# A change to a kernel

A Trainium2 kernel in Tile for eight cores. Each change is traced through the code before it is run; then its result is given, and at the end why.

## The inputs

From the reference program:

~~~python
kernel_name = 'mk_xattn_seq_d2_seqx_r2_90470f'
~~~

The reference program's inputs, by name, type and shape, before any split over the cores:

~~~text
x: bfloat16 [1, 4096, 512]
ctx_1024: bfloat16 [1, 3202, 512]
L0_xattn_W_q: bfloat16 [512, 128]
L0_xattn_W_k: bfloat16 [512, 128]
L0_xattn_W_v: bfloat16 [512, 128]
L0_xattn_W_o: bfloat16 [128, 512]
L0_xattn_w1: bfloat16 [512, 512]
L0_xattn_b1: bfloat16 [512]
L0_xattn_w2: bfloat16 [512, 512]
L0_xattn_b2: bfloat16 [512]
L1_xattn_Wq: bfloat16 [512, 512]
L1_xattn_Wkv: bfloat16 [1024, 512]
L1_xattn_Wo: bfloat16 [512, 512]
L1_xattn_bo: bfloat16 [512]
L1_xattn_ln_q_g: bfloat16 [512]
L1_xattn_ln_q_b: bfloat16 [512]
L1_xattn_ln_kv_g: bfloat16 [512]
L1_xattn_ln_kv_b: bfloat16 [512]
L1_xattn_W1: bfloat16 [2048, 512]
L1_xattn_b1: bfloat16 [2048]
L1_xattn_W2: bfloat16 [512, 2048]
L1_xattn_b2: bfloat16 [512]
~~~

## The kernel

This version passes the check below.

~~~python
import ml_dtypes
import numpy as np
from concourse import mybir
import concourse.bass as bass
A = mybir.AluOpType
F = mybir.ActivationFunctionType
dt = mybir.dt
BF, F32 = dt.bfloat16, dt.float32
GROUPS = [list(range(8))]
def input_shard_spec():
    e = ("core_a", "core_b", "hbm")
    return {
        "x": (None, e, None),
        "L1_xattn_Wkv": (e, None),
        "L0_xattn_w1": (e, None),
        "L0_xattn_w2": (e, None),
        "L1_xattn_Wq": (e, None),
        "L1_xattn_Wo": (e, None),
        "L1_xattn_W1": (e, None),
        "L1_xattn_W2": (None, e),
    }
def _consts():
    p = np.arange(128)
    c = {}
    c["ident"] = np.eye(128)
    c["even"] = ((p // 16) % 2 == 0)[:, None]
    c["odd"] = ((p // 16) % 2 == 1)[:, None]
    c["m0"] = p[:, None] // 16 == np.arange(8)[None, :]
    c["m1"] = np.stack(
        [(np.arange(16)[None, :] // 4 == g) & (p[:, None] // 32 == np.arange(16)[None, :] % 4) for g in range(4)], 1
    ).reshape(128, 64)
    c["vm"] = p[:, None] // 2 == np.arange(16)[None, :]
    off, cols, n = {}, [], 0
    for k, v in c.items():
        off[k] = (n, n + v.shape[1])
        n += v.shape[1]
        cols.append(v.astype(np.float32))
    return np.concatenate(cols, 1).astype(ml_dtypes.bfloat16), off
def kernel(tc, ins, outs):
    nc = tc.nc
    V, S, G, T = nc.vector, nc.scalar, nc.gpsimd, nc.tensor
    carr, coff = _consts()
    ctab = nc.inline_tensor(carr, name="const_table")
    pid = nc.sync.partition_id()
    stack = []
    def pool(**kw):
        c = tc.psum_pool(**kw) if kw.pop("psum", False) else tc.sbuf_pool(**kw)
        p = c.__enter__()
        stack.append(c)
        return p
    def close():
        stack.pop().__exit__(None, None, None)
    kp = pool(name="keep", bufs=1)
    ptp = pool(name="pp", bufs=4)
    tp = pool(name="t4", bufs=1)
    sp = pool(name="ps", bufs=2, psum=True)
    ap_ = pool(name="pa", bufs=1, psum=True)
    mp = pool(name="pm", bufs=1, psum=True)
    gp0 = pool(name="gat0", bufs=1)
    gp = pool(name="gat1", bufs=1)
    early = pool(name="early", bufs=1)
    ctx, x = ins["ctx_1024"], ins["x"]
    c_own = early.tile([128, 4, 512], BF, name="c_own")
    nc.sync.dma_start(
        out=c_own[:, 0:3, :], in_=ctx[0, bass.ds(pid * 384, 384), :].rearrange("(t p) d -> p t d", p=128)
    )
    cst = kp.tile([128, carr.shape[1]], BF, name="cst")
    S.dma_start(out=cst[:], in_=ctab[:, :])
    cs = lambda k: cst[:, coff[k][0] : coff[k][1]]
    ident = cs("ident")
    S.dma_start(out=c_own[:, 3, :], in_=ctx[0, 3072:3200, :])
    w0 = kp.tile([128, 3, 4, 128], BF, name="w0")
    x0 = kp.tile([128, 4, 512], BF, name="x0")
    xload = lambda q: q.dma_start(out=x0[:], in_=x[0, :, :].rearrange("(t p) d -> p t d", p=128))
    ld = lambda q, i, k: q.dma_start(
        out=w0[:, i, :, :], in_=ins["L0_xattn_" + k][:, :].rearrange("(t p) o -> p t o", p=128)
    )
    ld(S, 0, "W_k")
    xload(S)
    c_tail = kp.tile([2, 512], BF, name="c_tail")
    ld(nc.sync, 1, "W_v")
    ld(nc.sync, 2, "W_q")
    nc.sync.dma_start(out=c_tail[:], in_=ctx[0, 3200:3202, :])
    wkvN = early.tile([128, 512], BF, name="wkvN")
    S.dma_start(out=wkvN[:], in_=ins["L1_xattn_Wkv"][:, :])
    w4N = early.tile([64, 4, 512], BF, name="w4N")
    for i, k in enumerate(("L0_xattn_w1", "L0_xattn_w2", "L1_xattn_Wq", "L1_xattn_Wo")):
        nc.sync.dma_start(out=w4N[:, i, :], in_=ins[k][:, :])
    W1N = early.tile([128, 2, 512], BF, name="W1N")
    nc.sync.dma_start(out=W1N[:], in_=ins["L1_xattn_W1"][:, :].rearrange("(t p) d -> p t d", p=128))
    W2N = early.tile([128, 4, 256], BF, name="W2N")
    nc.sync.dma_start(out=W2N[:], in_=ins["L1_xattn_W2"][:, :].rearrange("(t p) d -> p t d", p=128))
    vecs = kp.tile([36, 128], BF, name="vecs")
    r = 0
    voff = {}
    for k in ("L1_xattn_ln_kv_g", "L1_xattn_ln_kv_b", "L1_xattn_ln_q_g", "L1_xattn_ln_q_b", "L0_xattn_b1", "L1_xattn_b1"):
        n = ins[k].shape[0] // 128
        nc.sync.dma_start(out=vecs[r : r + n, :], in_=ins[k][:].rearrange("(t p) -> t p", p=128))
        voff[k] = r
        r += n
    rows = kp.tile([1, 3, 512], BF, name="rows")
    for i, k in enumerate(("L0_xattn_b2", "L1_xattn_bo", "L1_xattn_b2")):
        nc.sync.dma_start(out=rows[:, i, :], in_=ins[k][None, :])
    wo0 = kp.tile([128, 512], BF, name="wo0")
    nc.sync.dma_start(out=wo0[:], in_=ins["L0_xattn_W_o"][:, :])
    ones = kp.tile([1, 128], BF, name="ones")
    V.memset(ones[:], 1.0)
    neghalf = kp.tile([128, 4], F32, name="neghalf")
    V.memset(neghalf[:], -0.5)
    def ptile(dtype=F32):
        v = mp.tile([128, 512], F32, name="m", tag="m")[:]
        return v if dtype == F32 else v.bitcast(dtype)
    vec = kp.tile([128, 36], F32, name="vec")
    vv = lambda k, i: vec[:, voff[k] + i : voff[k] + i + 1]
    copy = V.tensor_copy
    def rows_T(src, n, fin):
        for i in range(0, 4, 2):
            p = ptile(BF)
            for j in range(2):
                for t in range(n):
                    o = (j * n + t) * 128
                    T.transpose(p[:, o : o + 128], src[:, t, (i + j) * 128 : (i + j + 1) * 128], ident)
                if n == 4 and j == 0:
                    yield 430
            fin(i, p[:, 0 : 2 * n * 128].rearrange("p (j c) -> p j c", j=2))
            yield -215 * n if n < 4 else -430
    def idle(n):
        for _ in range(n):
            yield None
    def chain(*gens):
        for g in gens:
            yield from g
    def run(gen):
        for _ in gen:
            pass
    def bcast(dst, src):
        with tc.collective(replica_groups=GROUPS, shared_outs=[dst], sems=1) as cc:
            (rv,) = cc.sems
            inc = cc.remote_dma_broadcast_einops(dst, src, remote_sem=rv, repeat="R p f -> S p R f")
            cc.wait_inc(rv, inc, acquire=[dst])
    def big():
        t = sp.tile([128, 3, 512], F32, name="s", tag="s")
        return t[:].rearrange("p a b -> p (a b)")
    cT = early.tile([128, 4, 514], BF, name="cT")
    L0N = 384 + 3 * 136
    own0 = kp.tile([128, L0N], BF, name="own0")
    rem0 = kp.tile([128, 128 + 136], BF, name="rem0")
    kt0 = kp.tile([128, 2], BF, name="kt0")
    xT = early.tile([128, 4, 512], BF, name="xT")
    qe = kp.tile([128, 2, 512], BF, name="qe")
    mk = kp.tile([128, 2], F32, name="mk")
    gat0 = gp0.tile([128, 8, L0N], BF, name="gat0")
    kb0 = kp.tile([128, 8, 2], BF, name="kb0")
    vb0 = kp.tile([16, 2, 4, 17], BF, name="vb0")
    rep = kp.tile([128, 4, 16, 2], BF, name="rep")
    reph = kp.tile([128, 4, 16, 2], BF, name="reph")
    vm = cs("vm")
    wkvO = early.tile([128, 512], BF, name="wkvO")
    wkvG = early.tile([128, 8, 512], BF, name="wkvG")
    wkG = lambda g, i: wkvG[:, g, i * 128 : (i + 1) * 128]
    wvG = lambda i: wkvG[:, 4:8, i * 128 : (i + 1) * 128]
    ov = own0[:, 384:].rearrange("p (t h d) -> p t h d", t=3, d=17)
    rv_ = rem0[:, 128:264].rearrange("p (h d) -> p h d", d=17)
    V.memset(ov[:, :, :, 16:17], 1.0)
    V.memset(rv_[:, :, 16:17], 1.0)
    def startT(src, dst, tail):
        p = big().bitcast(BF)
        for i in range(4):
            for t in range(4):
                T.transpose(p[:, i * 512 + t * 128 : i * 512 + (t + 1) * 128], src[:, t, i * 128 : (i + 1) * 128], ident)
        if tail is not None:
            for i in range(4):
                T.transpose(p[:, 2048 + i * 2 : 2050 + i * 2], tail[:, i * 128 : (i + 1) * 128], ident[0:2, 0:2])
            copy(dst[:, :, 512:514], p[:, 2048:2056].rearrange("p (i c) -> p i c", c=2))
        S.copy(dst[:, 0:2, 0:512], p[:, 0:1024].rearrange("p (i c) -> p i c", i=2))
        copy(dst[:, 2:4, 0:512], p[:, 1024:2048].rearrange("p (i c) -> p i c", i=2))
    with tc.manual_schedule(engines={mybir.EngineType.PE, mybir.EngineType.Activation, mybir.EngineType.DVE}):
        warmup = kp.tile([1, 1], F32, name="warmup")
        V.memset(warmup[:], 0.0)
        S.activation(warmup[:], warmup[:], F.Exp)
        copy(mk[:, 0:1], cs("even"))
        copy(mk[:, 1:2], cs("odd"))
        startT(c_own, cT, c_tail)
        p = big()
        for i in range(4):
            T.matmul(p[:, 0:512], w0[:, 0, i, :], cT[:, i, 0:512], start=(i == 0), stop=(i == 3))
        for t in range(4):
            for i in range(4):
                T.matmul(
                    p[:, 1024 + t * 128 : 1024 + (t + 1) * 128], cT[:, i, t * 128 : (t + 1) * 128], w0[:, 1, i, :],
                    start=(t == 0 and i == 0), stop=(i == 3), skip_group_check=True,
                )
        pv_ = p[:, 1024:1536].rearrange("p (t h d) -> p t h d", t=4, d=16)
        copy(own0[:, 0:384], p[:, 0:384])
        S.copy(ov[:, :, :, 0:16], pv_[:, 0:3])
        bcast(gat0[:], own0[:])
        for i in range(4):
            T.matmul(p[:, 512:514], w0[:, 0, i, :], cT[:, i, 512:514], start=(i == 0), stop=(i == 3))
        copy(rem0[:, 0:128], p[:, 384:512])
        S.copy(rv_[:, :, 0:16], pv_[:, 3])
        copy(kt0[:], p[:, 512:514])
        startT(x0, xT, None)
        p = big()
        for i in range(4):
            T.matmul(p[:, 0:512], w0[:, 2, i, :], xT[:, i, :], start=(i == 0), stop=(i == 3))
        for e in range(2):
            V.tensor_scalar(qe[:, e, :], p[:, 0:512], mk[:, e : e + 1], None, op0=A.mult)
        V.tensor_tensor(
            kb0[:], kt0[:].unsqueeze(1).to_broadcast([128, 8, 2]), cs("m0").unsqueeze(2).to_broadcast([128, 8, 2]), op=A.mult
        )
        copy(rep[:], cT[:, :, 512:514].unsqueeze(2).to_broadcast([128, 4, 16, 2]))
        p = ptile()
        for i in range(4):
            T.matmul(p[0:16, 0:128], rep[:, i, 0:8, :], w0[:, 1, i, :], start=(i == 0), stop=(i == 3))
        vm0 = vm[0:16, 0:8].rearrange("p (g e) -> p e g", e=2)
        pv0 = p[0:16, 0:128].rearrange("p (g e d) -> p e g d", e=2, d=16)
        for e in range(2):
            V.tensor_tensor(vb0[:, e, :, 0:16], pv0[:, e], vm0[:, e].unsqueeze(2).to_broadcast([16, 4, 16]), op=A.mult)
            copy(vb0[:, e, :, 16], vm0[:, e])
    w4O = kp.tile([128, 4, 4, 64], BF, name="w4O")
    w4G = kp.tile([128, 8, 1024], BF, name="w4G")
    w4C = kp.tile([128, 2, 4, 512], BF, name="w4C")
    w4L = lambda k, i, o: w4C[:, k // 2, i, o * 128 : (o + 1) * 128]
    w4R = lambda k, i: w4G[:, :, k * 256 + i * 64 : k * 256 + (i + 1) * 64]
    WO = kp.tile([128, 2048], BF, name="WO")
    def wshards():
        p = ptile(BF)
        for i in range(4):
            T.transpose(p[:, i * 128 : (i + 1) * 128], wkvN[:, i * 128 : (i + 1) * 128], ident)
        copy(wkvO[:], p[:, 0:512])
        bcast(wkvG[:], wkvO[:])
        yield -430
    def wshards2():
        p = ptile(BF)
        for k in range(4):
            for i in range(4):
                o = k * 256 + i * 64
                T.transpose(p[:, o : o + 64], w4N[:, k, i * 128 : (i + 1) * 128], ident[0:64, 0:64])
            if k < 3:
                yield 215
        copy(w4O[:], p[:, 0:1024].rearrange("p (k i o) -> p k i o", k=4, i=4))
        bcast(w4G[:], w4O[:].rearrange("p k i o -> p (k i o)"))
        yield -215
        for h in range(2):
            p = ptile(BF)
            for a in range(2):
                for b in range(4):
                    src = W1N[:, a, b * 128 : (b + 1) * 128] if h == 0 else W2N[:, b, a * 128 : (a + 1) * 128]
                    T.transpose(p[:, (a * 4 + b) * 128 : (a * 4 + b + 1) * 128], src, ident)
                if a == 0:
                    yield 430
            copy(WO[:, h * 1024 : (h + 1) * 1024], p[:, 0:1024])
            yield -430
    L1N = 4 * 384 + 3 * 528
    rem1 = kp.tile([128, 4 * 128 + 528], BF, name="rem1")
    gat1 = gp.tile([128, 8, L1N], BF, name="gat1")
    kb1 = kp.tile([128, 4, 16, 2], BF, name="kb1")
    vb1 = kp.tile([32, 16, 33], BF, name="vb1")
    def ln(src, np_, n, nm, dst):
        st = kp.tile([128, n, 6], F32, name=nm + "st")
        mv = kp.tile([128, n, 2], F32, name=nm + "mv")
        rs = kp.tile([128, n], F32, name=nm + "rs")
        for t in range(n):
            V.bn_stats(st[:np_, t, :], src[:np_, t, :])
            V.bn_aggr(mv[:np_, t, :], st[:np_, t, :])
        V.tensor_scalar(rs[:np_, :], mv[:np_, :, 1], 1e-5, None, op0=A.add)
        G.tensor_tensor(rs[:np_, :], rs[:np_, :], neghalf[:np_, 0:n], op=A.pow)
        for t in range(n):
            V.tensor_scalar(
                dst[:np_, t, :], src[:np_, t, :], mv[:np_, t, 0:1], rs[:np_, t : t + 1], op0=A.subtract, op1=A.mult
            )
    def affine(dst, i0, p, g, b):
        for j in range(2):
            V.tensor_scalar(dst[:, i0 + j], p[:, j], vv(g, i0 + j), vv(b, i0 + j), op0=A.mult, op1=A.add)
    def l1_kv():
        hT = early.tile([128, 4, 514], BF, name="hT")
        xh = early.tile([128, 4, 512], BF, name="xh")
        xht = kp.tile([2, 1, 512], BF, name="xht")
        own1 = early.tile([128, L1N], BF, name="own1")
        kt1 = kp.tile([128, 4, 2], BF, name="kt1")
        p = ptile(BF)
        T.transpose(p[:, 0:36], vecs[:], ident[0:36, 0:36])
        copy(vec[:], p[:, 0:36])
        yield from wshards()
        ln(c_own, 128, 4, "cx", xh)
        yield None
        ln(c_tail[:].rearrange("p (t d) -> p t d", t=1), 2, 1, "cy", xht)
        yield from idle(4)
        kvg, kvb = "L1_xattn_ln_kv_g", "L1_xattn_ln_kv_b"
        yield from rows_T(xh, 4, lambda i, p: affine(hT[:, :, 0:512], i, p, kvg, kvb))
        p = ptile(BF)
        for i in range(4):
            T.transpose(p[:, i * 2 : i * 2 + 2], xht[:, 0, i * 128 : (i + 1) * 128], ident[0:2, 0:2])
        for i in range(4):
            V.tensor_scalar(hT[:, i, 512:514], p[:, i * 2 : i * 2 + 2], vv(kvg, i), vv(kvb, i), op0=A.mult, op1=A.add)
        yield -200
        for g in range(4):
            p = ptile()
            for i in range(4):
                T.matmul(p, wkG(g, i), hT[:, i, 0:512], start=(i == 0), stop=(i == 3))
                if i < 3:
                    yield 427
            copy(own1[:, g * 384 : (g + 1) * 384], p[:, 0:384])
            copy(rem1[:, g * 128 : (g + 1) * 128], p[:, 384:512])
            yield -427
        for t in range(4):
            p = ptile()
            for i in range(4):
                T.matmul(p, hT[:, i, t * 128 : (t + 1) * 128], wvG(i), start=(i == 0), stop=(i == 3))
                if i < 3:
                    yield 427
            d = (own1[:, 1536 + t * 528 : 1536 + (t + 1) * 528] if t < 3 else rem1[:, 512:1040]).rearrange("p (h d) -> p h d", d=33)
            copy(d[:, :, 0:32], p.rearrange("p (h d) -> p h d", d=32))
            V.memset(d[:, :, 32:33], 1.0)
            if t == 2:
                bcast(gat1[:], own1[:])
            yield -427
        p = ptile()
        for g in range(4):
            for i in range(4):
                T.matmul(
                    p[:, 2 * g : 2 * g + 2], wkG(g, i), hT[:, i, 512:514],
                    start=(g == 0 and i == 0), stop=(i == 3), skip_group_check=True,
                )
        copy(kt1[:].rearrange("p g k -> p (g k)"), p[:, 0:8])
        yield -450
        for g in range(4):
            V.tensor_tensor(
                kb1[:, g], kt1[:, g].unsqueeze(1).to_broadcast([128, 16, 2]),
                cs("m1")[:, g * 16 : (g + 1) * 16].unsqueeze(2).to_broadcast([128, 16, 2]), op=A.mult,
            )
        copy(reph[:], hT[:, :, 512:514].unsqueeze(2).to_broadcast([128, 4, 16, 2]))
        yield None
        p = ptile()
        for i in range(4):
            T.matmul(p[0:32, 0:512], reph[:, i, :, :], wvG(i), start=(i == 0), stop=(i == 3))
            yield 427
        V.tensor_tensor(
            vb1[:, :, 0:32], p[0:32, 0:512].rearrange("p (h d) -> p h d", d=32),
            vm[0:32, :].unsqueeze(2).to_broadcast([32, 16, 32]), op=A.mult,
        )
        copy(vb1[:, :, 32], vm[0:32, :])
        yield None
        yield from wshards2()
        yield from idle(8)
        for k in range(2):
            copy(
                w4C[:, k].rearrange("p i (r o) -> p r i o", r=8),
                w4G[:, :, k * 512 : k * 512 + 256].rearrange("p r (i o) -> p r i o", i=4),
            )
            yield None
    pend = []
    accT = ap_.tile([128, 512], F32, name="acc")
    zz = kp.tile([128, 120], BF, name="zz")
    V.memset(accT[:], 0.0)
    V.memset(zz[:], 0.0)
    spare = accT[:, 136:256]
    ngroup = [0]
    def warm(cols):
        while cols > 30:
            T.matmul(spare, ident, zz[:], start=False, stop=False, skip_group_check=True)
            cols -= 120
    def drain(n):
        while len(pend) > n:
            f, a = pend.pop(0)
            f(*a)
    def attention(ng, qn, scale, kf, qf, vf, tail_q, tail_k, ntail, acc_init, acc_out, dv, misc, rate, skip, burst, dense, fin):
        ptl = ptp.tile([32, 256], BF, name="ptl", tag="ptl", bufs=2)
        Pr = ptp.tile([128, 4, 512], BF, name="Pr", tag="Pr", bufs=1)
        accs = {}
        w = 4 * (dv + 1)
        nq = qn // 128
        nk = 512 // qn
        last = 24 // nk * 4 - 1
        def start_group(g):
            h = ngroup[0] % 2 * 256
            ngroup[0] += 1
            a = accs[g] = accT[:, h : h + nq * w]
            for qt in range(nq):
                T.matmul(
                    a[:, qt * w : (qt + 1) * w], ptl[0:ntail, qt * 128 : (qt + 1) * 128], acc_init(g),
                    start=False, stop=False, skip_group_check=True,
                )
            for j in range(4):
                pv1(g, j, Pr[:, j, g * qn : (g + 1) * qn], vf(24, g, j), False)
        def pv1(g, j, P, vap, stop):
            for qt in range(nq):
                o = qt * w + j * (dv + 1)
                T.matmul(
                    accs[g][:, o : o + dv + 1], P[:, qt * 128 : (qt + 1) * 128], vap,
                    start=False, stop=stop, skip_group_check=True,
                )
        def end_group(g):
            a = accs[g].rearrange("p (q h d) -> p q h d", q=nq, d=dv + 1)
            rc = ptp.tile([128, 2, 4], F32, name="rc", tag="rc")
            V.reciprocal(rc[:, 0:nq], a[:, :, :, dv])
            for qt in range(nq):
                V.tensor_tensor(
                    acc_out(g, qt), a[:, qt, :, 0:dv], rc[:, qt].unsqueeze(2).to_broadcast([128, 4, dv]), op=A.mult
                )
            V.memset(accs[g], 0.0)
        def pv(ch, P):
            for b, (g, u, j) in enumerate(ch):
                if g not in accs:
                    start_group(g)
                fin = u == last
                for n in range(nk):
                    pv1(g, j, P[:, b, n * qn : (n + 1) * qn], vf((u // 4) * nk + n, g, j), fin and n == nk - 1)
                if fin:
                    end_group(g)
        credit = burst
        units = [(g, u, u % 4) for g in range(ng) for u in range(last + 1)]
        chunks = [None, None] + [units[i : i + 3] for i in range(0, len(units), 3)]
        for ci, ch in enumerate(chunks):
            st = sp.tile([128, 3, 512], F32, name="s", tag="s")
            if ci < 2:
                js = (0, 1, 2) if ci == 0 else (3,)
                for g in range(ng):
                    for b, j in enumerate(js):
                        T.matmul(st[:, b, g * qn : (g + 1) * qn], kf(24, g, j), qf(g, j), start=True, stop=True)
                if ci == 1:
                    for n, (kk, qq) in enumerate(zip(tail_k, tail_q)):
                        T.matmul(st[0:ntail, 1, 0:qn], kk, qq, start=(n == 0), stop=(n == len(tail_k) - 1))
                    S.activation(ptl[0:ntail, 0:qn], st[0:ntail, 1, 0:qn], F.Exp, scale=scale)
                S.activation(
                    Pr[:, js[0] : js[-1] + 1, 0 : ng * qn], st[:, 0 : len(js), 0 : ng * qn], F.Exp, scale=scale
                )
            else:
                for n in range(nk):
                    for b, (g, u, j) in enumerate(ch):
                        T.matmul(st[:, b, n * qn : (n + 1) * qn], kf((u // 4) * nk + n, g, j), qf(g, j), start=True, stop=True)
                P = ptp.tile([128, 3, 512], BF, name="P", tag="P")
                S.activation(P[:], st[:], F.Exp, scale=scale)
                pend.append((pv, (ch, P)))
                drain(2)
            used = 0
            if ci >= skip and rate:
                credit += rate
                while credit > 0:
                    c = next(misc, -1)
                    if c == -1:
                        credit = 0
                        break
                    if c is None:
                        break
                    credit -= abs(c)
                    used += abs(c)
                    if c < 0:
                        break
            warm(dense - 1.2 * used)
            if fin and ci == len(chunks) - 3:
                run(misc)
    v0 = lambda kt, e, g: (
        (gat0[:, kt // 3, 384 + (kt % 3) * 136 : 384 + (kt % 3 + 1) * 136] if kt < 24 else rem0[:, 128:264])
        .rearrange("p (g e d) -> p g e d", e=2, d=17)[:, g, e, :]
    )
    k0 = lambda kt, g: (
        gat0[32 * g : 32 * g + 32, kt // 3, (kt % 3) * 128 : (kt % 3 + 1) * 128] if kt < 24 else rem0[32 * g : 32 * g + 32, 0:128]
    )
    o0 = kp.tile([128, 4, 4, 2, 16], BF, name="o0")
    kb0f = kb0[:].rearrange("p h k -> p (h k)")
    def attn0(hf, misc, rate, skip, burst=0, fin=False):
        q = lambda e, lo, hi: qe[lo:hi, e, hf * 256 : (hf + 1) * 256]
        attention(
            2, 256, 0.25, lambda kt, e, g: k0(kt, g), lambda e, g: q(e, 32 * g, 32 * g + 32), v0,
            [q(0, 0, 128), q(1, 0, 128)], [kb0f, kb0f], 16,
            lambda e: vb0[:, e, :, :].rearrange("p g d -> p (g d)"), lambda e, qt: o0[:, 2 * hf + qt, :, e, :], 16,
            misc, rate, skip, burst, 0, fin,
        )
    def bias_row(i, p):
        T.matmul(p, ones[:], rows[:, i, :], start=False, stop=True)
    t4 = lambda shape, nm, b=2: tp.tile(shape, BF, name=nm, tag=nm, bufs=b)
    x1 = x2 = x3 = x0
    q1 = kp.tile([128, 4, 512], BF, name="q1")
    def mm4(p, lhs, rhs, bias=None):
        for i in range(4):
            T.matmul(p, lhs(i), rhs(i), start=(i == 0), stop=(i == 3 and bias is None))
            if i < 3:
                yield 427
        if bias is not None:
            bias_row(bias, p)
    def mid(hf):
        hs = slice(2 * hf, 2 * hf + 2)
        o0T = t4([128, 256], "o0T")
        p = ptile(BF)
        for t in range(2):
            T.transpose(p[:, t * 128 : (t + 1) * 128], o0[:, 2 * hf + t].rearrange("p g e d -> p (g e d)"), ident)
        copy(o0T[:], p[:, 0:256])
        yield -214
        yield None
        for t in range(2):
            p = ptile()
            T.matmul(p, o0T[:, t * 128 : (t + 1) * 128], wo0[:], start=True, stop=True)
            V.tensor_tensor(x1[:, 2 * hf + t, :], p, x0[:, 2 * hf + t, :], op=A.add)
            yield -427
        yield None
        x1T = t4([128, 4, 256], "xT")
        yield from rows_T(x1[:, hs], 2, lambda i, p: copy(x1T[:, i : i + 2, :], p))
        f0 = t4([128, 4, 256], "f0", 1)
        for o in range(0, 4, 2):
            p = ptile()
            for j in range(2):
                for i in range(4):
                    T.matmul(
                        p[:, j * 256 : (j + 1) * 256], w4L(0, i, o + j), x1T[:, i, :],
                        start=(j == 0 and i == 0), stop=(i == 3), skip_group_check=True,
                    )
                    if i % 2 and not (i == 3 and j == 1):
                        yield 427
            for j in range(2):
                V.tensor_scalar(f0[:, o + j, :], p[:, j * 256 : (j + 1) * 256], vv("L0_xattn_b1", o + j), 0.0, op0=A.add, op1=A.max)
            yield -427
        for t in range(2):
            p = ptile()
            yield from mm4(p, lambda i: f0[:, i, t * 128 : (t + 1) * 128], lambda i: w4R(1, i), 0)
            V.tensor_tensor(x2[:, 2 * hf + t, :], p, x1[:, 2 * hf + t, :], op=A.add)
            yield -850
        xh2 = t4([128, 2, 512], "xh2", 1)
        ln(x2[:, hs], 128, 2, "q%d" % hf, xh2)
        yield from idle(5)
        h2T = t4([128, 4, 256], "xT")
        yield from rows_T(xh2, 2, lambda i, p: affine(h2T, i, p, "L1_xattn_ln_q_g", "L1_xattn_ln_q_b"))
        for g in range(0, 4, 2):
            p = ptile()
            for j in range(2):
                for i in range(4):
                    T.matmul(
                        p[:, j * 256 : (j + 1) * 256], w4L(2, i, g + j), h2T[:, i, :],
                        start=(j == 0 and i == 0), stop=(i == 3), skip_group_check=True,
                    )
                    if i % 2 and not (i == 3 and j == 1):
                        yield 427
            copy(q1[:, g : g + 2, hf * 256 : (hf + 1) * 256], p.rearrange("p (j c) -> p j c", j=2))
            yield -427
    v1 = lambda kt, h: (
        gat1[:, kt // 3, 1536 + (kt % 3) * 528 + h * 33 : 1536 + (kt % 3) * 528 + (h + 1) * 33]
        if kt < 24 else rem1[:, 512 + h * 33 : 512 + (h + 1) * 33]
    )
    k1 = lambda kt, g, j: (
        gat1[32 * j : 32 * j + 32, kt // 3, g * 384 + (kt % 3) * 128 : g * 384 + (kt % 3 + 1) * 128]
        if kt < 24 else rem1[32 * j : 32 * j + 32, g * 128 : (g + 1) * 128]
    )
    o1 = {}
    def attn1(qi, misc, rate, skip, burst=0):
        o1[qi] = tp.tile([128, 1, 16, 32], BF, name="o1", tag="o1", bufs=2)
        q = lambda g, lo, hi: q1[lo:hi, g, qi * 128 : (qi + 1) * 128]
        attention(
            4, 128, 32.0**-0.5, k1, lambda g, j: q(g, 32 * j, 32 * j + 32), lambda kt, g, j: v1(kt, 4 * g + j),
            [q(g, 0, 128) for g in range(4)], [kb1[:, g].rearrange("p h k -> p (h k)") for g in range(4)], 32,
            lambda g: vb1[:, 4 * g : 4 * g + 4, :].rearrange("p h d -> p (h d)"),
            lambda g, qt: o1[qi][:, 0, 4 * g : 4 * g + 4, :], 32, misc, rate, skip, burst, 500, qi == 0,
        )
    def post(qi, tailend):
        one = slice(qi, qi + 1)
        o1T = t4([128, 4, 128], "yT")
        yield from rows_T(o1[qi][:].rearrange("p t h d -> p t (h d)"), 1, lambda i, p: copy(o1T[:, i : i + 2, :], p))
        p = ptile()
        yield from mm4(p, lambda i: o1T[:, i, :], lambda i: w4R(3, i), 1)
        V.tensor_tensor(x3[:, qi, :], p, x2[:, qi, :], op=A.add)
        yield -850
        yield None
        x3T = t4([128, 4, 128], "yT")
        yield from rows_T(x3[:, one], 1, lambda i, p: copy(x3T[:, i : i + 2, :], p))
        f1 = t4([128, 16, 128], "f1", 1)
        for o in range(0, 16, 4):
            p = (big() if tailend else ptile())[:, 0:512]
            for j in range(4):
                for i in range(4):
                    T.matmul(
                        p[:, j * 128 : (j + 1) * 128], W1L(i, o + j), x3T[:, i, :],
                        start=(j == 0 and i == 0), stop=(i == 3), skip_group_check=True,
                    )
                if j < 3:
                    yield 427
            hb = tp.tile([128, 4, 128], F32, name="hb", tag="hb", bufs=2)
            e = tp.tile([128, 4, 128], F32, name="sg", tag="sg", bufs=2)
            for j in range(4):
                V.tensor_scalar(hb[:, j], p[:, j * 128 : (j + 1) * 128], vv("L1_xattn_b1", o + j), None, op0=A.add)
            S.activation(e[:], hb[:], F.Tanh, scale=0.5)
            G.tensor_scalar(e[:], e[:], 0.5, 0.5, op0=A.mult, op1=A.add)
            V.tensor_tensor(f1[:, o : o + 4, :], hb[:], e[:], op=A.mult)
            yield -427
        y = t4([128, 512], "y")
        p = ptile()
        for i in range(16):
            T.matmul(p, f1[:, i, :], W2R(i), start=(i == 0), stop=False)
            yield 427
        bias_row(2, p)
        V.tensor_tensor(y[:], p, x3[:, qi, :], op=A.add)
        yield -427
        yg = late["p"].tile([128, 8, 512], BF, name="yg", tag="yg")
        bcast(yg[:], y[:])
        for r in range(0, 8, 4):
            (nc.scalar if r and tailend else nc.sync).dma_start(
                out=outs[0][0].rearrange("(r t p) d -> t p r d", p=128, t=4)[qi, :, r : r + 4, :], in_=yg[:, r : r + 4, :]
            )
        yield None
    eng = {mybir.EngineType.PE, mybir.EngineType.Activation}
    none = iter(())
    late = {}
    def tolate():
        close()
        late["p"] = pool(name="late", bufs=1, reuse_waits="tile")
        late["W"] = late["p"].tile([128, 8, 2048], BF, name="WG")
        bcast(late["W"][:], WO[:])
        yield None
    W1L = lambda i, o: late["W"][:, o // 2, (o % 2) * 512 + i * 128 : (o % 2) * 512 + (i + 1) * 128]
    W2R = lambda i: late["W"][:, i // 2, 1024 + (i % 2) * 512 : 1024 + (i % 2 + 1) * 512]
    with tc.manual_schedule(engines=eng):
        m = l1_kv()
        attn0(0, m, 450.0, 2, 0.0)
        m = chain(m, mid(0), tolate())
        attn0(1, m, 450.0, 4, 0.0, True)
        attn1(0, mid(1), 550.0, 4, 1500.0)
        m = none
        for qi in (1, 2, 3):
            m = chain(m, post(qi - 1, False))
            attn1(qi, m, 620.0, 4, 1500.0)
        drain(0)
    run(m)
    run(post(3, True))
    while stack:
        close()
~~~

## The check

Each version is built for the chip and then run in the instruction-level simulator with its race detector on. The run must end, and the outputs must be finite and agree with the reference within bounds. A version can fail by a data race, a semaphore race, a deadlock, NaN or inf, wrong values, a read of memory that it has not written, or a refusal by the build. The simulator fills memory that was never written with NaN and refuses most reads of bytes that still belong to an earlier tile. Tile gives a tile its slot at its first write; tiles of one tag take their slots in the order in which the code first writes them, while other ready work may be reordered; a deadlock over slots is found when the kernel is built.

## Change 1, to the kernel above

~~~diff
--- before.py
+++ after.py
@@ -76,13 +76,13 @@
         out=w0[:, i, :, :], in_=ins["L0_xattn_" + k][:, :].rearrange("(t p) o -> p t o", p=128)
     )
     ld(S, 0, "W_k")
-    xload(S)
+    xload(nc.sync)
     c_tail = kp.tile([2, 512], BF, name="c_tail")
-    ld(nc.sync, 1, "W_v")
-    ld(nc.sync, 2, "W_q")
-    nc.sync.dma_start(out=c_tail[:], in_=ctx[0, 3200:3202, :])
+    ld(S, 1, "W_v")
+    ld(S, 2, "W_q")
+    S.dma_start(out=c_tail[:], in_=ctx[0, 3200:3202, :])
     wkvN = early.tile([128, 512], BF, name="wkvN")
-    S.dma_start(out=wkvN[:], in_=ins["L1_xattn_Wkv"][:, :])
+    nc.sync.dma_start(out=wkvN[:], in_=ins["L1_xattn_Wkv"][:, :])
     w4N = early.tile([64, 4, 512], BF, name="w4N")
     for i, k in enumerate(("L0_xattn_w1", "L0_xattn_w2", "L1_xattn_Wq", "L1_xattn_Wo")):
         nc.sync.dma_start(out=w4N[:, i, :], in_=ins[k][:, :])
@@ -141,6 +141,16 @@
     def big():
         t = sp.tile([128, 3, 512], F32, name="s", tag="s")
         return t[:].rearrange("p a b -> p (a b)")
+    accT = ap_.tile([128, 512], F32, name="acc")
+    zi = kp.tile([128, 128], BF, name="zi")
+    V.memset(zi[:], 0.0)
+    V.memset(accT[:], 0.0)
+    spare = accT[:, 136:256]
+    ngroup = [0]
+    def warm(cols):
+        while cols > 30:
+            T.matmul(spare, zi[:], zi[:, 0:120], start=False, stop=False, skip_group_check=True)
+            cols -= 120
     cT = early.tile([128, 4, 514], BF, name="cT")
     L0N = 384 + 3 * 136
     own0 = kp.tile([128, L0N], BF, name="own0")
@@ -163,27 +173,46 @@
     rv_ = rem0[:, 128:264].rearrange("p (h d) -> p h d", d=17)
     V.memset(ov[:, :, :, 16:17], 1.0)
     V.memset(rv_[:, :, 16:17], 1.0)
-    def startT(src, dst, tail):
+    def startT(src, dst):
         p = big().bitcast(BF)
         for i in range(4):
-            for t in range(4):
+            for t in (3, 0, 1, 2):
                 T.transpose(p[:, i * 512 + t * 128 : i * 512 + (t + 1) * 128], src[:, t, i * 128 : (i + 1) * 128], ident)
-        if tail is not None:
-            for i in range(4):
-                T.transpose(p[:, 2048 + i * 2 : 2050 + i * 2], tail[:, i * 128 : (i + 1) * 128], ident[0:2, 0:2])
-            copy(dst[:, :, 512:514], p[:, 2048:2056].rearrange("p (i c) -> p i c", c=2))
+        copy(dst[:, 2:4, 0:512], p[:, 1024:2048].rearrange("p (i c) -> p i c", i=2))
         S.copy(dst[:, 0:2, 0:512], p[:, 0:1024].rearrange("p (i c) -> p i c", i=2))
-        copy(dst[:, 2:4, 0:512], p[:, 1024:2048].rearrange("p (i c) -> p i c", i=2))
-    with tc.manual_schedule(engines={mybir.EngineType.PE, mybir.EngineType.Activation, mybir.EngineType.DVE}):
+    def tail0():
+        p = ptile(BF)
+        for i in range(4):
+            T.transpose(p[:, i * 2 : i * 2 + 2], c_tail[:, i * 128 : (i + 1) * 128], ident[0:2, 0:2])
+        copy(cT[:, :, 512:514], p[:, 0:8].rearrange("p (i c) -> p i c", c=2))
+        copy(rep[:], cT[:, :, 512:514].unsqueeze(2).to_broadcast([128, 4, 16, 2]))
+        p = ptile()
+        for i in range(4):
+            T.matmul(p[:, 256:258], w0[:, 0, i, :], cT[:, i, 512:514], start=(i == 0), stop=(i == 3), skip_group_check=True)
+        for i in range(4):
+            T.matmul(p[0:16, 0:128], rep[:, i, 0:8, :], w0[:, 1, i, :], start=False, stop=(i == 3), skip_group_check=True)
+        copy(kt0[:], p[:, 256:258])
+        V.tensor_tensor(
+            kb0[:], kt0[:].unsqueeze(1).to_broadcast([128, 8, 2]), cs("m0").unsqueeze(2).to_broadcast([128, 8, 2]), op=A.mult
+        )
+        vm0 = vm[0:16, 0:8].rearrange("p (g e) -> p e g", e=2)
+        pv0 = p[0:16, 0:128].rearrange("p (g e d) -> p e g d", e=2, d=16)
+        for e in range(2):
+            V.tensor_tensor(vb0[:, e, :, 0:16], pv0[:, e], vm0[:, e].unsqueeze(2).to_broadcast([16, 4, 16]), op=A.mult)
+            copy(vb0[:, e, :, 16], vm0[:, e])
+    def start():
         warmup = kp.tile([1, 1], F32, name="warmup")
         V.memset(warmup[:], 0.0)
         S.activation(warmup[:], warmup[:], F.Exp)
         copy(mk[:, 0:1], cs("even"))
         copy(mk[:, 1:2], cs("odd"))
-        startT(c_own, cT, c_tail)
+        warm(120 * 42)
+        startT(c_own, cT)
+        startT(x0, xT)
         p = big()
-        for i in range(4):
-            T.matmul(p[:, 0:512], w0[:, 0, i, :], cT[:, i, 0:512], start=(i == 0), stop=(i == 3))
+        for i in (2, 3, 0, 1):
+            T.matmul(p[:, 0:512], w0[:, 0, i, :], cT[:, i, 0:512], start=(i == 2), stop=(i == 1))
+        copy(own0[:, 0:384], p[:, 0:384])
         for t in range(4):
             for i in range(4):
                 T.matmul(
@@ -191,32 +220,21 @@
                     start=(t == 0 and i == 0), stop=(i == 3), skip_group_check=True,
                 )
         pv_ = p[:, 1024:1536].rearrange("p (t h d) -> p t h d", t=4, d=16)
-        copy(own0[:, 0:384], p[:, 0:384])
         S.copy(ov[:, :, :, 0:16], pv_[:, 0:3])
-        bcast(gat0[:], own0[:])
-        for i in range(4):
-            T.matmul(p[:, 512:514], w0[:, 0, i, :], cT[:, i, 512:514], start=(i == 0), stop=(i == 3))
+        with tc.collective(replica_groups=GROUPS, shared_outs=[gat0[:]], sems=2) as cc:
+            sk, sv = cc.sems
+            ik = cc.remote_dma_broadcast_einops(gat0[:, :, 0:384], own0[:, 0:384], remote_sem=sk, repeat="R p f -> S p R f")
+            iv = cc.remote_dma_broadcast_einops(gat0[:, :, 384:], own0[:, 384:], remote_sem=sv, repeat="R p f -> S p R f")
+            cc.wait_inc(sk, ik, acquire=[gat0[:, :, 0:384]])
+            cc.wait_inc(sv, iv, acquire=[gat0[:, :, 384:]])
         copy(rem0[:, 0:128], p[:, 384:512])
         S.copy(rv_[:, :, 0:16], pv_[:, 3])
-        copy(kt0[:], p[:, 512:514])
-        startT(x0, xT, None)
         p = big()
-        for i in range(4):
-            T.matmul(p[:, 0:512], w0[:, 2, i, :], xT[:, i, :], start=(i == 0), stop=(i == 3))
+        for i in (2, 3, 0, 1):
+            T.matmul(p[:, 0:512], w0[:, 2, i, :], xT[:, i, :], start=(i == 2), stop=(i == 1))
         for e in range(2):
             V.tensor_scalar(qe[:, e, :], p[:, 0:512], mk[:, e : e + 1], None, op0=A.mult)
-        V.tensor_tensor(
-            kb0[:], kt0[:].unsqueeze(1).to_broadcast([128, 8, 2]), cs("m0").unsqueeze(2).to_broadcast([128, 8, 2]), op=A.mult
-        )
-        copy(rep[:], cT[:, :, 512:514].unsqueeze(2).to_broadcast([128, 4, 16, 2]))
-        p = ptile()
-        for i in range(4):
-            T.matmul(p[0:16, 0:128], rep[:, i, 0:8, :], w0[:, 1, i, :], start=(i == 0), stop=(i == 3))
-        vm0 = vm[0:16, 0:8].rearrange("p (g e) -> p e g", e=2)
-        pv0 = p[0:16, 0:128].rearrange("p (g e d) -> p e g d", e=2, d=16)
-        for e in range(2):
-            V.tensor_tensor(vb0[:, e, :, 0:16], pv0[:, e], vm0[:, e].unsqueeze(2).to_broadcast([16, 4, 16]), op=A.mult)
-            copy(vb0[:, e, :, 16], vm0[:, e])
+        tail0()
     w4O = kp.tile([128, 4, 4, 64], BF, name="w4O")
     w4G = kp.tile([128, 8, 1024], BF, name="w4G")
     w4C = kp.tile([128, 2, 4, 512], BF, name="w4C")
@@ -342,7 +360,7 @@
         copy(vb1[:, :, 32], vm[0:32, :])
         yield None
         yield from wshards2()
-        yield from idle(8)
+        yield from idle(4)
         for k in range(2):
             copy(
                 w4C[:, k].rearrange("p i (r o) -> p r i o", r=8),
@@ -350,21 +368,11 @@
             )
             yield None
     pend = []
-    accT = ap_.tile([128, 512], F32, name="acc")
-    zz = kp.tile([128, 120], BF, name="zz")
-    V.memset(accT[:], 0.0)
-    V.memset(zz[:], 0.0)
-    spare = accT[:, 136:256]
-    ngroup = [0]
-    def warm(cols):
-        while cols > 30:
-            T.matmul(spare, ident, zz[:], start=False, stop=False, skip_group_check=True)
-            cols -= 120
     def drain(n):
         while len(pend) > n:
             f, a = pend.pop(0)
             f(*a)
-    def attention(ng, qn, scale, kf, qf, vf, tail_q, tail_k, ntail, acc_init, acc_out, dv, misc, rate, skip, burst, dense, fin):
+    def attention(ng, qn, scale, kf, qf, vf, tail_q, tail_k, ntail, acc_init, acc_out, dv, misc, rate, skip, burst, dense, fin, pre=0):
         ptl = ptp.tile([32, 256], BF, name="ptl", tag="ptl", bufs=2)
         Pr = ptp.tile([128, 4, 512], BF, name="Pr", tag="Pr", bufs=1)
         accs = {}
@@ -434,6 +442,9 @@
                 pend.append((pv, (ch, P)))
                 drain(2)
             used = 0
+            if ci == 1:
+                while pre > 0:
+                    pre -= abs(next(misc) or 0)
             if ci >= skip and rate:
                 credit += rate
                 while credit > 0:
@@ -459,13 +470,13 @@
     )
     o0 = kp.tile([128, 4, 4, 2, 16], BF, name="o0")
     kb0f = kb0[:].rearrange("p h k -> p (h k)")
-    def attn0(hf, misc, rate, skip, burst=0, fin=False):
+    def attn0(hf, misc, rate, skip, burst=0, fin=False, pre=0):
         q = lambda e, lo, hi: qe[lo:hi, e, hf * 256 : (hf + 1) * 256]
         attention(
             2, 256, 0.25, lambda kt, e, g: k0(kt, g), lambda e, g: q(e, 32 * g, 32 * g + 32), v0,
             [q(0, 0, 128), q(1, 0, 128)], [kb0f, kb0f], 16,
             lambda e: vb0[:, e, :, :].rearrange("p g d -> p (g d)"), lambda e, qt: o0[:, 2 * hf + qt, :, e, :], 16,
-            misc, rate, skip, burst, 0, fin,
+            misc, rate, skip, burst, 0, fin, pre,
         )
     def bias_row(i, p):
         T.matmul(p, ones[:], rows[:, i, :], start=False, stop=True)
@@ -595,7 +606,7 @@
                 out=outs[0][0].rearrange("(r t p) d -> t p r d", p=128, t=4)[qi, :, r : r + 4, :], in_=yg[:, r : r + 4, :]
             )
         yield None
-    eng = {mybir.EngineType.PE, mybir.EngineType.Activation}
+    eng = {mybir.EngineType.PE, mybir.EngineType.Activation, mybir.EngineType.DVE}
     none = iter(())
     late = {}
     def tolate():
@@ -607,10 +618,11 @@
     W1L = lambda i, o: late["W"][:, o // 2, (o % 2) * 512 + i * 128 : (o % 2) * 512 + (i + 1) * 128]
     W2R = lambda i: late["W"][:, i // 2, 1024 + (i % 2) * 512 : 1024 + (i % 2 + 1) * 512]
     with tc.manual_schedule(engines=eng):
+        start()
         m = l1_kv()
-        attn0(0, m, 450.0, 2, 0.0)
+        attn0(0, m, 480.0, 2, 0.0, False, 1200)
         m = chain(m, mid(0), tolate())
-        attn0(1, m, 450.0, 4, 0.0, True)
+        attn0(1, m, 480.0, 4, 0.0, True)
         attn1(0, mid(1), 550.0, 4, 1500.0)
         m = none
         for qi in (1, 2, 3):
~~~

### Trace

1. Hunks in order.
   - DMA issue: `xload` and `wkvN` move to `nc.sync`; `W_v`, `W_q` and `c_tail` move to `S`.
   - `accT`, `spare`, `ngroup` and `warm` move up. `zz` [128,120] becomes `zi` [128,128], which is both operands of `warm`.
   - `startT` loses its tail, takes t in order 3,0,1,2, and swaps its two copies.
   - `tail0` (new, tag "m") gathers the tail work.
   - `start()` wraps the opening, with `warm(120 * 42)` and K order 2,3,0,1.
   - The `gat0` broadcast becomes two parts on two semaphores.
   - `idle(8)` becomes `idle(4)`; `attention` gains `pre`; rates go from 450 to 480.
   - `eng` gains DVE, and `start()` runs inside that single manual block.

2. DMA queues. Every destination (`x0`, `w0[:, 1]`, `w0[:, 2]`, `c_tail`, `wkvN`) keeps one DMA writer under the same name. Sync and ACT are both HWDGE issuers, and these are plain copies without a cast. Readers wait through Tile's dependencies, not queue order.

3. Names. `start` is called after all definitions, so its closures must still hold the right objects. `xT`, `cT`, `x0`, `rep`, `kt0`, `kb0`, `vb0`, `vm`, `ov`, `rv_` and `mk` are bound once at kernel level. `x1 = x2 = x3 = x0` adds aliases and does not rebind `x0`. `startT(x0, xT)` comes before `mid` overwrites `x0` through `x1`. No remaining line names `zz`.

4. Warm matmuls at the start. Who writes `spare` and `zi` first? `V.memset(accT[:], 0.0)` and `V.memset(zi[:], 0.0)` precede them. The 42 matmuls use `start=False` with zero times zero. By the Trainium skill, such a matmul adds where the written bit is set and overwrites where it is clear; both give 0. Columns 136:256 lie outside the accumulators: attn0 uses 0:136 and 256:392 (w=68, nq=2), attn1 uses 0:132 and 256:388. Zero weights in place of `ident` do not alter the product.

5. PSUM slots in `start`. Tag "s" has two slots of three banks: `startT(c_own)` takes slot 0, `startT(x0)` slot 1, the K/V tile slot 0, the q tile slot 1. K/V matmuls into slot 0 need `cT`, whose copies are that slot's last reads. The q tile likewise follows the `xT` copies. Transposes fill 2048 bf16 elements, which is banks 0 and 1; DVE reads bank 1 and ACT bank 0. Total banks: 6 + 1 + 1 = 8.

6. K order. `for i in (2, 3, 0, 1)` has `start=(i == 2)` and `stop=(i == 1)`, so the first trip clears and the last stops. K occupies p[:, 0:512] (bank 0) and V p[:, 1024:1536] (bank 2). The V group's only start is t=0, i=0; later t write other columns whose bits are clear, so they overwrite and then add.

7. `tail0`. Transposes give four aligned pairs in columns 0:8, copied to `cT[:, :, 512:514]` before `rep` and the matmuls read them. On the next "m" tile, i=0 into p[:, 256:258] with `start` clears the whole bank in all four quadrants. Could the second group, p[0:16, 0:128] with `start=False`, add to stale data? Its columns were cleared and are not among 256:258, so i=0 overwrites and i=1..3 accumulate. There is no second `start` to disturb the first group. `kt0`, `kb0` and `vb0` are then read from written regions. Each DVE tensor_tensor has at most one PSUM input. `vb0` is written whole: columns 0:16, then 16.

8. Split collective. Are K and V both complete before use? `ik` covers gat0[:, :, 0:384] from own0[:, 0:384]; `iv` covers 384: from own0[:, 384:]. The widths 384 + 408 = 792 = L0N leave no gap. Each part has its own semaphore with its own `wait_inc` and `acquire`. `k0` reads columns below 384 and `v0` reads 384 upward, matching the two acquires. The 1.0 columns of `ov` were memset before. One collective holds `shared_outs=[gat0[:]]`, so readiness of the destination covers both. The builder's lowering is not printed; nothing in the lines joins the increments of `sk` and `sv`.

9. DVE in program order. Could a DVE instruction wait on something later in the program? Generators advance one at a time, and each writer is coded before its reader. `ln` waits on a GPSIMD `pow` coded before its use. `hb`, Tanh, the GPSIMD scale and `f1` also run forward. The deferred `pv` needs a check: the last `end_group` of an attention is emitted at ci=3 of the next (pend holds 3 at ci=2 and pops one; ci=3 pops the second). The `mid` and `post` generators start no earlier than ci=4 through `skip`=4, so `o0` and `o1` are complete in code order. `o1` has two slots; qi=2 reuses that of qi=0, whose readers open `post(0)` during `attn1(1)`. This order has no backward edge.

10. `pre`=1200 in attn0(0) at ci=1. `wshards` gives 430, leaving 770; the Nones give 0; `rows_T` gives 430 (340 left) and 430 (-90), then the loop stops. `next` is far from exhaustion. These steps use tag "m" only after `tail0` has finished with it, while `st` and `Pr` belong to other tags. Each core has copied and sent `wkvO` before its `ln`, so a DVE stall there cannot withhold a peer's data.

11. `idle(4)`. The `w4C` copies reach DVE sooner and stall until `w4G` is acquired; the send of `w4O` precedes them in code order. `fin=True` in attn0(1) still runs `l1_kv`, `mid(0)` and `tolate` out before attn1, so `q1`, `gat1` and `late["W"]` have writers ahead of readers. `close()` in `tolate` follows the last reads of `early` tiles.

12. SBUF bytes per partition: keep 59240, pp 17536, t4 27648, gat0 12672, gat1 49920, early 45184; total 212200 against 212992 (208 KiB). Rounding each tile up to 32 bytes adds about 408, giving 212608, still under. `late` (32768 + 8192 = 40960) is smaller than `early`. The growth of `zi` over `zz` is 16 bytes.

13. Weighing. The riskiest new accesses are the two-part `gat0` receive, closed by the two disjoint `acquire` slices, and the `start=False` group in `tail0`, closed by the bank-wide clear at p[:, 256:258]. Full DVE program order is the remaining exposure to deadlock, and step 9 finds no cycle. No fault follows from the printed lines, so the forecast is a pass.

Verdict before the run: it passes the check (chance of passing: 82 in 100).

### Result

The version passed the check.

## Why change 1 passed

A near version was refused by the build:

~~~text
ValueError: Not enough space for pool "early" with 44.15625 kb per partition, max_allocated=0 in MemoryType.SB. There was 44.125 kb per partition left
Pool allocated at kernel.py:56
~~~

From that version to this one:

~~~diff
--- before.py
+++ after.py
@@ -143,8 +143,6 @@
         return t[:].rearrange("p a b -> p (a b)")
     accT = ap_.tile([128, 512], F32, name="acc")
-    zz = kp.tile([128, 120], BF, name="zz")
     zi = kp.tile([128, 128], BF, name="zi")
     V.memset(zi[:], 0.0)
-    V.memset(zz[:], 0.0)
     V.memset(accT[:], 0.0)
     spare = accT[:, 136:256]
@@ -152,5 +150,5 @@
     def warm(cols):
         while cols > 30:
-            T.matmul(spare, zi[:], zz[:], start=False, stop=False, skip_group_check=True)
+            T.matmul(spare, zi[:], zi[:, 0:120], start=False, stop=False, skip_group_check=True)
             cols -= 120
     cT = early.tile([128, 4, 514], BF, name="cT")
~~~

The version holds because the longer `zi` replaces `zz` instead of joining it. SBUF is almost full, and `early` is the pool that runs out.

The 12 tiles of `early` total 45184 bytes. Rounding the two [128, 4, 514] tiles from 4112 to 4128 gives 45216 bytes, the message's 44.15625 kb. The near version had 44.125 kb, or 45184 bytes, left: 32 too few.

That version kept `zz = kp.tile([128, 120], BF, name="zz")`, 240 bytes and 256 after rounding, beside the 256-byte `zi`. Without it 45440 bytes are left, a margin of 224.

The line that allows the removal is `T.matmul(spare, zi[:], zi[:, 0:120], start=False, stop=False, skip_group_check=True)`. One zeroed tile serves as both operands, the moving slice still matches the 120 columns of `spare`, and the product is still zero.

The deciding rule comes from the message: the pool's bytes must fit in what is left. The 32-byte rounding follows from the tile shapes and the message together.

On a chip. No chip run of this version is shown, and a pass in the simulator leaves that open.

The trace in hindsight. The forecast was right. Step 12 decided it: its pool sums recount correctly, 212608 bytes in all after rounding.

Step 12 is false in its limit, "212200 against 212992". The near version's other pools take 167648 bytes, and 45184 were left, so the limit here was 212832. The margin is 224 bytes, not 384. With 212992 the near version, at 212864, would have seemed to fit, yet it was refused. The Trainium skill gives only about 208 KiB; what takes the other 160 bytes is not printed.

Step 13 named the split receive and the `start=False` group in `tail0` as the riskiest accesses and left space out. Step 8's remark on destination readiness rested on unprinted lowering. The pass settles, for the simulator, the doubts about the split receive and about DVE program order.

To carry over. When a change adds or replaces a tile in nearly full SBUF, total every pool open at the same time with each tile rounded up to 32 bytes, and treat a margin of a few hundred bytes under about 208 KiB as undecided.
